# A change to a kernel

A Trainium2 kernel in raw Bass. Each change is traced through the code before it is run; then its result is given, and at the end why.

## The kernel

This version passes the check below. Parts that the changes do not touch are left out, as marked.

~~~python
from contextlib import ExitStack
import concourse.bass as bass
from concourse import mybir
F32 = mybir.dt.float32
F32R = mybir.dt.float32r
BF16 = mybir.dt.bfloat16
I32 = mybir.dt.int32
U32 = mybir.dt.uint32
ALU = mybir.AluOpType
ACT = mybir.ActivationFunctionType
AX = mybir.AxisListType
P = 128
HEADS = 12
ALPHA = 0.35
EPS = 1e-5
FOUR_THIRDS_DOWN = 1.3333332538604736
EXPONENT_BITS = 0x7F800000
HPU = 4
TILE_COLS = 32
PARTS = 3
PRODUCTS = 7
Q_PART = (0, 0, 0, 1, 1, 1, 2)
K_PART = (0, 1, 2, 0, 1, 2, 0)
Q_RUNS = ((0, 3, 0, 0), (3, 3, 1, 0), (6, 1, 2, 0))
K_RUNS = ((0, 3, 0, 1), (3, 3, 0, 1), (6, 1, 0, 0))
LEAD = 7
def decoder_layer(nc, x, emb, qkv_w, qkv_b, proj_w, proj_b, ffn_w1, ffn_b1, ffn_w2, out):
    BATCH, SEQ = x.shape
    C = emb.shape[1]
    F = ffn_w1.shape[0]
    HD = C // HEADS
    SCALE = float(HD) ** -0.5
    CH = C // 2
    CB = C - P
    WIDE = P + 2 * CB
    TT = SEQ // P
    NT = BATCH * TT
    GROUPS = HEADS // HPU
    STACK = PRODUCTS * HD
    ROWS = STACK + PARTS
    KT = TT
    FT = F // P
    UNIT_CH = HPU * HD
    UNITS = BATCH * GROUPS
    BLOCKS = (((0, 0), (0, 1)), ((1, 0), (1, 1)), ((0, 2), (1, 2)))
    QKT = len(BLOCKS)
    qk_parts = nc.dram_tensor("qk_parts", [BATCH, QKT, PARTS, P, SEQ], BF16, kind="Internal").ap()
    out_t = out.rearrange("b (p t) c -> b p t c", p=P)
    with ExitStack() as ctx:
        def sb(name, shape, dt=F32):
            return ctx.enter_context(nc.sbuf_tensor(name, shape, dt))
        def sem(name):
            return ctx.enter_context(nc.semaphore(name))
        ps = ctx.enter_context(nc.psum_tensor("ps", [P, 8, 512], F32))
        ids = sb("ids", [P, NT], I32)
        h = sb("h", [P, NT, C])
        z = sb("z", [P, 2, TT, WIDE])
        stats = sb("stats", [P, NT, 6])
        mv = sb("mv", [P, NT, 2])
        rstd = sb("rstd", [P, NT])
        minus_half = sb("minus_half", [P, TT])
        eps = sb("eps", [P, 1])
        root = sb("root", [P, NT])
        ident = sb("ident", [P, P])
        ident16 = sb("ident16", [P, P], BF16)
        prob = sb("prob", [P, KT, HPU, SEQ])
        def borrow(kt, at, *shape):
            room = prob[:, kt:kt + 2, :, :].rearrange("p k h n -> p (k h n)")
            return room[:, at:at + shape[0] * shape[1]].rearrange("p (a b) -> p a b", a=shape[0])
        wq_nat = borrow(0, 0, QKT, WIDE)
        w1_nat = borrow(0, QKT * WIDE, FT, WIDE)
        wv_nat = borrow(0, (QKT + FT) * WIDE, 2, WIDE)[0:CH]
        wp_nat = borrow(0, (QKT + FT + 2) * WIDE, 2, WIDE)[0:CH]
        qk32, rest = borrow(2, 0, QKT, SEQ), borrow(2, QKT * SEQ, QKT, SEQ)
        a_cur = borrow(0, 0, TT, WIDE)
        hid32 = borrow(0, TT * WIDE, 2, SEQ)
        qkvT = [sb(f"qkvT_{n}", [P, 2, 3 * C], F32R) for n in ("hi", "lo")]
        projT = [sb(f"projT_{n}", [P, 2, C], F32R) for n in ("hi", "lo")]
        w1T = [sb(f"w1T_{n}", [P, 2, F], F32R) for n in ("hi", "lo")]
        w2 = sb("w2", [P, FT, C])
        w2s = [sb(f"w2_{n}", [P, FT, C], F32R) for n in ("hi", "lo")]
        vbias = sb("vbias", [P, C])
        pbias = sb("pbias", [P, C])
        X = [[sb(f"X{i}_{n}", [P, SEQ], F32R) for n in ("hi", "lo", "both")] for i in range(2)]
        b1 = sb("b1", [P, FT])
        qkb = sb("qkb", [P, QKT])
        qkb_s = sb("qkb_s", [P, QKT])
        qk_scale = sb("qk_scale", [P, QKT])
        xT = sb("xT", [P, 2, BATCH * SEQ])
        attn = xT[:, :, :].rearrange("p a (b c) -> p (a b) c", c=UNIT_CH)[:, 0:UNITS * TT, :].rearrange(
            "p (u t) c -> p u t c", u=UNITS)
        xmax_b = sb("xmax_b", [P, 2, BATCH])
        xmax = sb("xmax", [P, 2])
        wmax_p = sb("wmax_p", [P, 2, 2])
        wmax = sb("wmax", [P, 2])
        powers = sb("powers", [P, 2, 2])
        xpow = sb("xpow", [P, 2])
        wpow = sb("wpow", [P, 2])
        raw = sb("raw", [P, 2])
        raw43 = sb("raw43", [P, 2])
        cs = sb("cs", [P, 2])
        inv = sb("inv", [P, 2])
        parts = sb("parts", [P, QKT, PARTS, SEQ], BF16)
        v_all = sb("v_all", [P, BATCH, KT, C])
        QS = [sb(f"QS{g}", [ROWS, HPU, SEQ], BF16) for g in range(GROUPS)]
        KS = [sb(f"KS{g}", [ROWS, HPU, SEQ], BF16) for g in range(GROUPS)]
        VU = [sb(f"VU{g}", [P, KT, HPU, TILE_COLS]) for g in range(GROUPS)]
        negmax = sb("negmax", [P, TT, HPU])
        negrest = sb("negrest", [P, TT, HPU])
        mparts = sb("mparts", [P, TT, PARTS, HPU], BF16)
        mrows = sb("mrows", [PARTS * HPU, SEQ], BF16)
        o_sb = sb("o_sb", [P, SEQ])
        rden = sb("rden", [P, TT, HPU])
        hid = [sb(f"hid_{n}", [P, FT, SEQ], F32R) for n in ("hi", "lo")]
        newton = sb("newton", [P, 3, NT])
        ids_in = sem("ids_in")
        gathered = [sem(f"gathered{b}") for b in range(BATCH)]
        wq_in, wp_in, w1_in, small_in, w2_in = (sem(n) for n in ("wq_in", "wp_in", "w1_in", "small_in", "w2_in"))
        consts = sem("consts")
        stats_done, aggr_done, rstd_steps, z_done = (sem(n) for n in ("stats_done", "aggr_done", "rstd_steps", "z_done"))
        root_done, wv_in = sem("root_done"), sem("wv_in")
        w_hi_done, w_lo_done, bias_added = sem("w_hi_done"), sem("w_lo_done"), sem("bias_added")
        wmax_steps, w2_hi_done, w2_lo_done, doubled = (sem(n) for n in ("wmax_steps", "w2_hi_done", "w2_lo_done", "doubled"))
        turned, untied = sem("turned"), sem("untied")
        xmax_steps, xmax_ready, wmax_ready = (sem(n) for n in ("xmax_steps", "xmax_ready", "wmax_ready"))
        xpow_ready, wpow_ready, cs_steps, w_scaled = (sem(n) for n in ("xpow_ready", "wpow_ready", "cs_steps", "w_scaled"))
        filled = sem("filled")
        qkb_ready = sem("qkb_ready")
        x_hi_done, x_lo_done, qk_mm, qk_taken, v_mm, v_taken = (sem(n) for n in ("x_hi_done", "x_lo_done", "qk_mm", "qk_taken", "v_mm", "v_taken"))
        hi_done, rest_done, mid_done, lo_done = (sem(n) for n in ("hi_done", "rest_done", "mid_done", "lo_done"))
        stored = [sem(f"stored{j}") for j in range(QKT)]
        qk_in = [sem(f"qk_in{g}") for g in range(GROUPS)]
        m_in = [sem(f"m_in{g}") for g in range(GROUPS)]
        vu_ready = sem("vu_ready")
        a_mm, a_read = sem("a_mm"), sem("a_read")
        m_parts, m_turned, m_taken = (sem(n) for n in ("m_parts", "m_turned", "m_taken"))
        b_mm, p_ready = sem("b_mm"), sem("p_ready")
        pv_done = sem("pv_done")
        o_taken, o_turned, rden_ready, attn_ready = (sem(n) for n in ("o_taken", "o_turned", "rden_ready", "attn_ready"))
        a_copied, a_turned, aT_hi, aT_lo, proj_mm, h1_ready = (sem(n) for n in ("a_copied", "a_turned", "aT_hi", "aT_lo", "proj_mm", "h1_ready"))
        stats2, aggr2, eps2, rstd2, z2_done, z_turned, zT_hi, zT_lo = (sem(n) for n in ("stats2", "aggr2", "eps2", "rstd2", "z2_done", "z_turned", "zT_hi", "zT_lo"))
        f1_mm, gelu_done, hid_hi, hid_lo, f2_mm, y_ready, y_out = (sem(n) for n in ("f1_mm", "gelu_done", "hid_hi", "hid_lo", "f2_mm", "y_ready", "y_out"))
        def nat(tile, rows, j, c):
            return tile[0:rows, j, c * P:(c + 1) * P]
        weight_jobs = [(wq_in, 96, [(nat(wq_nat, P, j, c), j * P) for j in range(QKT)], qkvT, c, 0) for c in range(2)]
        weight_jobs += [(wv_in, 16, [(nat(wv_nat, CH, j, c), c * C + j * CH) for c in range(2) for j in range(2)],
                         qkvT, None, 2 * C)]
# ... lines 148 to 151 left out
        JOB_COLS = 3 * P
        def job_views(n):
            _, _, _, dst, c, col = weight_jobs[n]
            bank = ps[:, 4 + n % 4, 0:JOB_COLS]
            if c is None:
                return (bank.rearrange("p (c n) -> p c n", c=2), *(d[:, :, col:col + C] for d in dst))
            return (bank, *(d[:, c, col:col + JOB_COLS] for d in dst))
        WJ = len(weight_jobs)
        PAIRS = HPU // 2
        Q_DMAS = 16 * (len(Q_RUNS) + len(K_RUNS))
        M_DMAS = 16 * PARTS
        EARLY = ((0,) * (QKT + TT), (0,) * (QKT + TT), (0, 0, 0, 0, 0, 1, 1), (3, 3, 3, 2, 2, 2, 2))
        def wait_apart(engine, semaphore, value):
            engine.wait_ge(semaphore, value)
            engine.sem_inc(passed, 1)
        passed = sem("passed")
        block = ctx.enter_context(nc.Block())
        @block.sync
        def _(sp):
            sp.dma_start(ids[:, :].rearrange("p (b t) -> p b t", t=TT), x.rearrange("b (p t) -> p b t", t=TT)).then_inc(ids_in, 16)
            for tile, halves in enumerate(BLOCKS):
                for half, (side, g) in enumerate(halves):
                    row = side * C + g * UNIT_CH
                    sp.dma_start(wq_nat[half * UNIT_CH:(half + 1) * UNIT_CH, tile, 0:C],
                                 qkv_w[row:row + UNIT_CH, :].rearrange("(h d) c -> d h c", d=HD)).then_inc(wq_in, 16)
            sp.dma_start(wv_nat[:, :, 0:C], qkv_w[2 * C:3 * C, :].rearrange("(j p) c -> p j c", p=CH)).then_inc(wv_in, 16)
            sp.dma_start(wp_nat[:, :, 0:C], proj_w.rearrange("(j p) c -> p j c", p=CH)).then_inc(wp_in, 16)
            sp.dma_start(w1_nat[:, :, 0:C], ffn_w1.rearrange("(j p) c -> p j c", p=P)).then_inc(w1_in, 16)
            for tile, halves in enumerate(BLOCKS):
                for half, (side, g) in enumerate(halves):
                    row = side * C + g * UNIT_CH
                    sp.dma_start(qkb[half * UNIT_CH:(half + 1) * UNIT_CH, tile:tile + 1],
                                 qkv_b[row:row + UNIT_CH].rearrange("(h d o) -> d h o", d=HD, o=1),
                                 allow_slow_non_contiguous=True).then_inc(small_in, 16)
            sp.dma_start(vbias[:, :], qkv_b[2 * C:3 * C].rearrange("(a c) -> a c", a=1).broadcast_to([P, C])).then_inc(small_in, 16)
            sp.dma_start(pbias[:, :], proj_b.rearrange("(a c) -> a c", a=1).broadcast_to([P, C])).then_inc(small_in, 16)
            sp.dma_start(b1[:, :], ffn_b1.rearrange("(j p) -> p j", p=P), allow_slow_non_contiguous=True).then_inc(small_in, 16)
            sp.dma_start(w2[:, :, :], ffn_w2.rearrange("(j p) c -> p j c", p=P)).then_inc(w2_in, 16)
            def store_parts(b, tiles=range(QKT)):
                for tile in tiles:
                    sp.wait_ge(lo_done, QKT * b + tile + 1)
                    sp.dma_start(qk_parts[b, tile].rearrange("n r s -> r n s"), parts[:, tile, :, :]).then_inc(stored[tile], 16)
            def load_unit(b, g):
                for to, side, (n, count, first, step) in [(QS[g], 0, run) for run in Q_RUNS] + [(KS[g], 1, run) for run in K_RUNS]:
                    tile, half = next((i, j) for i in range(QKT) for j in range(2) if BLOCKS[i][j] == (side, g))
                    rows = slice(half * UNIT_CH, (half + 1) * UNIT_CH)
                    last = first + (count if step else 1)
                    piece = qk_parts[bass.ds(b, 1), tile, first:last, rows, :].rearrange(
                        "o n (d h) s -> (o n) d (h s)", d=HD).broadcast_to([count, HD, HPU * SEQ])
                    sp.dma_start(to[n * HD:(n + count) * HD, :, :].rearrange("r h s -> r (h s)"), piece).then_inc(qk_in[g], 16)
            store_parts(0, (0, 1))
            sp.wait_ge(filled, 11)
            sp.wait_ge(stored[0], 16)
            sp.wait_ge(stored[1], 16)
            load_unit(0, 0)
            store_parts(0, (2,))
            store_parts(1)
            load_unit(0, 1)
            store_parts(2)
            sp.wait_ge(stored[2], 16)
            load_unit(0, 2)
            store_parts(3)
            for tile in range(QKT):
                sp.wait_ge(stored[tile], 16 * BATCH)
            with sp.Fori(1, BATCH) as b:
                for g in range(GROUPS):
                    sp.wait_ge(b_mm, PAIRS * KT * (GROUPS * (b - 1) + g + 1))
                    load_unit(b, g)
            with sp.Fori(0, BATCH) as b:
                sp.wait_ge(y_ready, 2 + 2 * b + 2)
                sp.dma_start(out_t[bass.ds(b, 1), :, :, :].rearrange("o p t c -> p (o t) c"),
                             h[:, bass.ds(TT * b, TT), :]).then_inc(y_out, 16)
            sp.wait_ge(y_out, 16 * BATCH)
        @block.gpsimd
        def _(gp):
            gp.wait_ge(ids_in, 16)
            def gather(b):
                for t in range(b * TT, (b + 1) * TT):
                    gp.indirect_dma_start(
                        out=h[:, t, :], out_offset=None, in_=emb[:, :],
                        in_offset=bass.IndirectOffsetOnAxis(ap=ids[:, t:t + 1], axis=0),
                    ).then_inc(gathered[b], 16)
            gather(0)
            gp.memset(ident[:, :], 0.0).then_inc(consts, 1)
            gp.memset(ident16[:, :], 0.0).then_inc(consts, 1)
            gp.wait_ge(consts, 2)
            for m in (ident, ident16):
                gp.affine_select(out=m[:, :], in_=m[:, :], compare_op=ALU.not_equal, fill=1.0,
                                 base=0, pattern=[[-1, P]], channel_multiplier=1).then_inc(consts, 1)
            gather(1)
            gather(2)
            gather(3)
            gp.wait_ge(wmax_ready, 1)
            gp.wait_ge(filled, 4)
            gp.tensor_tensor(wpow[:, :], wmax[:, :], powers[:, 1, :], ALU.pow).then_inc(wpow_ready, 1)
            gp.wait_ge(xmax_ready, 1)
            gp.tensor_tensor(xpow[:, :], xmax[:, :], powers[:, 0, :], ALU.pow).then_inc(xpow_ready, 1)
            for n in range(QKT * BATCH):
                tile = n % QKT
                gp.wait_ge(mid_done, n + 1)
                gp.tensor_tensor(parts[:, tile, 2, :], rest[:, tile, :], parts[:, tile, 1, :], ALU.subtract).then_inc(lo_done, 1)
            def copy_v(b, g):
                chs = slice(g * UNIT_CH, (g + 1) * UNIT_CH)
                gp.tensor_tensor(
                    VU[g][:, :, :, 0:HD],
                    v_all[:, bass.ds(b, 1), :, chs].rearrange("p o t (h c) -> p (o t) h c", c=HD),
                    vbias[:, chs].rearrange("p (h c) -> p h c", c=HD).unsqueeze(1).broadcast_to([P, KT, HPU, HD]),
                    ALU.add).then_inc(vu_ready, 1)
            gp.wait_ge(v_taken, TT * BATCH)
            gp.wait_ge(filled, 17)
            for g in range(GROUPS):
                copy_v(0, g)
            gp.wait_ge(z_done, 2 * NT)
            gp.tensor_tensor(h[:, :, :], h[:, :, :], pbias[:, :].unsqueeze(1).broadcast_to([P, NT, C]),
                             ALU.add).then_inc(bias_added, 1)
            gp.wait_ge(w2_in, 16)
            gp.tensor_copy(w2s[0][:, :, :], w2[:, :, :]).then_inc(w2_hi_done, 1)
            gp.wait_ge(w2_hi_done, 1)
            gp.tensor_tensor(w2s[1][:, :, :], w2[:, :, :], w2s[0][:, :, :].bitcast(F32), ALU.subtract).then_inc(w2_lo_done, 1)
            with gp.Fori(1, BATCH) as b:
                for g in range(GROUPS):
                    gp.wait_ge(pv_done, KT + KT * (GROUPS * (b - 1) + g + 1))
                    copy_v(b, g)
            def rstd_of(b):
                wait_apart(gp, aggr2, TT * b + TT)
                gp.tensor_scalar(rstd[:, 0:TT], mv[:, 0:TT, 1], EPS, None, ALU.add).then_inc(eps2, 1)
                gp.wait_ge(eps2, b + 1)
                gp.tensor_tensor(rstd[:, 0:TT], rstd[:, 0:TT], minus_half[:, 0:TT], ALU.pow).then_inc(rstd2, 1)
# ... lines 280 to 284 left out
        def _(act):
            def roots(b):
                here = slice(b * TT, (b + 1) * TT)
                act.wait_ge(aggr_done, TT * (b + 1))
                act.activation(root[:, here], mv[:, here, 1], ACT.Sqrt, bias=eps[:, 0:1]).then_inc(root_done, 1)
            act.wait_ge(filled, 1)
            for n in range(WJ):
# ... lines 292 to 295 left out
            for b in range(BATCH):
                if b + 1 < BATCH:
                    roots(b + 1)
                for k in (2 * b, 2 * b + 1):
                    act.wait_ge(turned, WJ + k + 1)
                    act.activation(xT[:, k % 2, b * SEQ:(b + 1) * SEQ], ps[:, k % 4, :], ACT.Copy).then_inc(untied, 1)
            act.wait_ge(qkb_ready, 1)
            act.wait_ge(filled, 17)
            def smooth_hi(b):
                if b >= 2:
                    act.wait_ge(v_mm, TT * (b - 1))
                for c, to in ((0, X[b % 2][0]), (1, X[b % 2][2])):
                    act.activation(to[:, :], xT[:, c, b * SEQ:(b + 1) * SEQ], ACT.Copy,
                                   scale=inv[:, c:c + 1]).then_inc(x_hi_done, 1)
            def max_rows(b, g, first=False):
                act.wait_ge(m_turned, GROUPS * b + g + 1)
                if not first:
                    before = (b, g - 1) if g else (b - 1, GROUPS - 1)
                    act.wait_ge(m_in[before[1]], M_DMAS * (before[0] + 1))
                act.activation(mrows[:, :], ps[0:PARTS * HPU, 7, :].bitcast(BF16)[:, 0:SEQ],
                               ACT.Copy).then_inc(m_taken, 1)
                act.wait_ge(m_taken, GROUPS * b + g + 1)
                for n in range(PARTS):
                    act.dma_start(QS[g][STACK + n:STACK + n + 1, :, :], mrows[n * HPU:(n + 1) * HPU, :]).then_inc(m_in[g], 16)
            def qkv_out(b, first=False):
                for tile in range(QKT):
                    act.wait_ge(qk_mm, QKT * b + tile + 1)
                    if not first:
                        act.wait_ge(lo_done, QKT * (b - 1) + tile + 1)
                        act.wait_ge(stored[tile], 16 * b)
                    act.activation(qk32[:, tile, :], ps[:, 2 + tile, :], ACT.Identity, bias=qkb_s[:, tile:tile + 1],
                                   scale=qk_scale[:, tile:tile + 1]).then_inc(qk_taken, 1)
                    act.activation(parts[:, tile, 0, :], ps[:, 2 + tile, :], ACT.Identity, bias=qkb_s[:, tile:tile + 1],
                                   scale=qk_scale[:, tile:tile + 1]).then_inc(hi_done, 1)
                for t in range(TT):
                    act.wait_ge(v_mm, TT * b + t + 1)
                    act.activation(v_all[:, b, t, :], ps[:, 5 + t % 3, 0:C], ACT.Copy).then_inc(v_taken, 1)
            act.wait_ge(cs_steps, 5)
            smooth_hi(0)
            for b in range(BATCH):
                if b + 1 < BATCH:
                    smooth_hi(b + 1)
                qkv_out(b, first=b == 0)
            max_rows(0, 0, first=True)
            def exps(step, kt):
                for pair in range(PAIRS):
                    act.wait_ge(b_mm, PAIRS * step + pair + 1)
                    if pair == 0:
                        act.wait_ge(pv_done, step + 1)
                    act.activation(prob[:, kt, 2 * pair:2 * pair + 2, :],
                                   ps[:, 2 + 2 * pair:4 + 2 * pair, :], ACT.Exp).then_inc(p_ready, 1)
            def out_copy(unit):
                act.wait_ge(pv_done, KT + KT * (unit + 1))
                act.wait_ge(o_turned, 1 + unit)
                act.activation(o_sb[:, :], ps[:, 6, :], ACT.Copy).then_inc(o_taken, 1)
            exps(0, 0)
            def unit_exps(b, g, last=False):
                unit = GROUPS * b + g
                exps(KT * unit + 1, 1)
                exps(KT * unit + 2, 2)
                if not last:
                    nb, ng = (b, g + 1) if g + 1 < GROUPS else (b + 1, 0)
                    max_rows(nb, ng)
                exps(KT * unit + 3, 3)
                if not last:
                    exps(KT * unit + 4, 0)
                out_copy(unit)
# ... lines 363 to 367 left out
            def copy_attn(b):
                rows = attn[:, bass.ds(GROUPS * b, GROUPS), :, :].rearrange("p g t c -> p t g c")
                act.activation(a_cur[:, :, 0:P].rearrange("p t (g c) -> p t g c", g=2), rows[:, :, 0:2, :],
                               ACT.Copy).then_inc(a_copied, 1)
                act.activation(a_cur[:, :, P:WIDE].rearrange("p t (g c) -> p t g c", g=2),
                               rows[:, :, 2:3, :].broadcast_to([P, TT, 2, CB]), ACT.Copy).then_inc(a_copied, 1)
            def high(b, buffer, ready, done):
                for c, to in ((0, buffer[0]), (1, buffer[2])):
                    act.wait_ge(ready, 2 * b + c + 1)
                    act.activation(to[:, :], ps[:, c, :], ACT.Copy).then_inc(done, 1)
            def gelus(b):
                for m in range(FT):
                    act.wait_ge(f1_mm, FT * b + m + 1)
                    act.wait_ge(hid_lo, FT * b + m + 1)
                    act.activation(hid32[:, m % 2, :], ps[:, 4 + m % 2, :], ACT.Gelu, bias=b1[:, m:m + 1]).then_inc(gelu_done, 1)
            def act_batch(b, last=False):
                high(b + 1, X[0], a_turned, aT_hi)
                gelus(b)
                if not last:
                    copy_attn(b + 2)
                high(b + 1, X[1], z_turned, zT_hi)
# ... lines 389 to 398 left out
        def _(dve):
# ... lines 400 to 414 left out
            for tile, loaded, count in ((wq_nat, wq_in, 96), (wv_nat, wv_in, 16), (wp_nat, wp_in, 16), (w1_nat, w1_in, 16)):
                dve.wait_ge(loaded, count)
                dve.tensor_copy(tile[:, :, C:WIDE], tile[:, :, P:C]).then_inc(doubled, 1)
            def normal(to, rows, t, done):
                dve.tensor_scalar(to[:, 0:P], rows[:, 0:P], mv[:, t, 0:1], rstd[:, t:t + 1],
                                  ALU.subtract, ALU.mult).then_inc(done, 1)
                dve.tensor_scalar(to[:, P:WIDE].rearrange("p (a c) -> p a c", a=2),
                                  rows[:, P:C].unsqueeze(1).broadcast_to([P, 2, CB]), mv[:, t, 0:1], rstd[:, t:t + 1],
                                  ALU.subtract, ALU.mult).then_inc(done, 1)
            def low_weights(n):
                bank, hi, lo = job_views(n)
                dve.wait_ge(w_hi_done, n + 1)
                if n < 2:
                    dve.tensor_reduce(wmax_p[:, 0, n:n + 1], bank, AX.X, ALU.max,
                                      apply_absolute_value=True).then_inc(wmax_steps, 1)
                if n == 2:
                    dve.tensor_reduce(wmax_p[:, 1, :], bank, AX.X, ALU.max,
                                      apply_absolute_value=True).then_inc(wmax_steps, 1)
                dve.tensor_tensor(lo, bank, hi.bitcast(F32), ALU.subtract).then_inc(w_lo_done, 1)
            def largest(b):
                dve.wait_ge(untied, 2 * (b + 1))
                dve.tensor_reduce(xmax_b[:, :, b], xT[:, :, b * SEQ:(b + 1) * SEQ], AX.X, ALU.max,
                                  apply_absolute_value=True).then_inc(xmax_steps, 1)
            for n in range(WJ):
                low_weights(n)
            for b in range(BATCH):
# ... lines 441 to 464 left out
                if b == 0:
                    dve.wait_ge(wmax_steps, 3)
                    dve.tensor_tensor(wmax[:, :], wmax_p[:, 0, :], wmax_p[:, 1, :], ALU.max).then_inc(wmax_ready, 1)
                    dve.wait_ge(small_in, 16 * 9)
                    dve.tensor_tensor(qkb_s[:, :], qkb[:, :], qk_scale[:, :], ALU.mult).then_inc(qkb_ready, 1)
                else:
                    largest(b - 1)
# ... lines 472 to 485 left out
            def row_maximum(n, head, t):
                dve.wait_ge(a_mm, n + 1)
                dve.tensor_reduce(negmax[:, t, head:head + 1], ps[:, t % 2, :], AX.X, ALU.max,
                                  negate=True).then_inc(a_read, 1)
            def split_maximum(unit):
                dve.wait_ge(a_read, HPU * TT * (unit + 1))
                if not (isinstance(unit, int) and unit == 0):
                    dve.wait_ge(m_turned, unit)
                dve.tensor_copy(mparts[:, :, 0, :], negmax[:, :, :]).then_inc(m_parts, 1)
                dve.wait_ge(m_parts, 4 * unit + 1)
                dve.tensor_tensor(negrest[:, :, :], negmax[:, :, :], mparts[:, :, 0, :], ALU.subtract).then_inc(m_parts, 1)
                dve.wait_ge(m_parts, 4 * unit + 2)
                dve.tensor_copy(mparts[:, :, 1, :], negrest[:, :, :]).then_inc(m_parts, 1)
                dve.wait_ge(m_parts, 4 * unit + 3)
                dve.tensor_tensor(mparts[:, :, 2, :], negrest[:, :, :], mparts[:, :, 1, :], ALU.subtract).then_inc(m_parts, 1)
            def smooth_lo(b):
                hi, lo, both = X[b % 2]
                tokens = slice(b * SEQ, (b + 1) * SEQ)
                dve.wait_ge(x_hi_done, 2 * b + 1)
                dve.scalar_tensor_tensor(lo[:, :], xT[:, 0, tokens], inv[:, 0:1], hi[:, :].bitcast(F32),
                                         ALU.mult, ALU.subtract).then_inc(x_lo_done, 1)
                dve.wait_ge(x_hi_done, 2 * b + 2)
                dve.scalar_tensor_tensor(both[CB:P, :], xT[CB:P, 1, tokens], inv[CB:P, 1:2],
                                         both[CB:P, :].bitcast(F32), ALU.mult, ALU.subtract).then_inc(x_lo_done, 1)
            for c in range(2):
                for part in qkvT:
                    dve.tensor_scalar(part[:, c, :], part[:, c, :].bitcast(F32), cs[:, c:c + 1], None,
                                      ALU.mult).then_inc(w_scaled, 1)
                if c == 0:
                    smooth_lo(0)
            def split(b, tile):
                n = QKT * b + tile + 1
                dve.wait_ge(qk_taken, n)
                dve.wait_ge(hi_done, n)
                dve.tensor_tensor(rest[:, tile, :], qk32[:, tile, :], parts[:, tile, 0, :], ALU.subtract).then_inc(rest_done, 1)
                dve.wait_ge(rest_done, n)
                dve.tensor_copy(parts[:, tile, 1, :], rest[:, tile, :]).then_inc(mid_done, 1)
            def chunk_maximum(chunk):
                for t in range(TT):
                    row_maximum(TT * chunk + t, chunk % HPU, t)
            def early_maxima(n, count):
                for i in range(n, n + count):
                    row_maximum(i, i // TT % HPU, i % TT)
                    if i == HPU * TT - 1:
                        split_maximum(0)
                return n + count
            early = 0
            for b in range(BATCH):
                if b + 1 < BATCH:
                    smooth_lo(b + 1)
                for tile in range(QKT):
                    split(b, tile)
                    early = early_maxima(early, EARLY[b][tile])
                early = early_maxima(early, sum(EARLY[b][QKT:]))
            early_maxima(early, LEAD * TT - early)
            def normalise(unit):
                o = ps[:, 7, :].rearrange("p (t h c) -> p t h c", t=TT, h=HPU)
                dve.wait_ge(o_turned, 1 + unit + 1)
                dve.reciprocal(rden[:, :, :], o[:, :, :, HD:HD + 1].rearrange("p t h o -> p t (h o)")).then_inc(rden_ready, 1)
                dve.wait_ge(rden_ready, unit + 1)
                dve.tensor_tensor(
                    attn[:, bass.ds(unit, 1), :, :].rearrange("p o t (h d) -> p (o t) h d", d=HD), o[:, :, :, 0:HD],
                    rden[:, :, :].unsqueeze(3).broadcast_to([P, TT, HPU, HD]), ALU.mult).then_inc(attn_ready, 1)
# ... lines 549 to 556 left out
            normalise(UNITS - 1)
            def low(b, buffer, hi_done, done):
                hi, lo, both = buffer
                dve.wait_ge(hi_done, 2 * b + 1)
                dve.tensor_tensor(lo[:, :], ps[:, 0, :], hi[:, :].bitcast(F32), ALU.subtract).then_inc(done, 1)
                dve.wait_ge(hi_done, 2 * b + 2)
                dve.tensor_tensor(both[CB:P, :], ps[CB:P, 1, :], both[CB:P, :].bitcast(F32),
                                  ALU.subtract).then_inc(done, 1)
            def residual_and_norm(b):
                for i in range(2):
                    rows = h[:, bass.ds(TT * b + 2 * i, 2), :]
                    dve.wait_ge(proj_mm, 2 * b + i + 1)
                    dve.tensor_tensor(rows, ps[:, 2 + i, :].rearrange("p (t c) -> p t c", t=2)[:, :, 0:C], rows,
                                      ALU.add).then_inc(h1_ready, 1)
                wait_apart(dve, h1_ready, 2 * b + 2)
# ... lines 572 to 579 left out
            def split_hidden(b):
                for m in range(FT):
                    dve.wait_ge(gelu_done, FT * b + m + 1)
                    dve.tensor_copy(hid[0][:, m, :], hid32[:, m % 2, :]).then_inc(hid_hi, 1)
                    dve.wait_ge(hid_hi, FT * b + m + 1)
                    dve.tensor_tensor(hid[1][:, m, :], hid32[:, m % 2, :], hid[0][:, m, :].bitcast(F32),
                                      ALU.subtract).then_inc(hid_lo, 1)
            def result(b, i):
                rows = h[:, bass.ds(TT * b + 2 * i, 2), :]
                dve.wait_ge(f2_mm, 2 * b + i + 1)
                dve.tensor_tensor(rows, ps[:, 6 + i, :].rearrange("p (t c) -> p t c", t=2)[:, :, 0:C], rows,
                                  ALU.add).then_inc(y_ready, 1)
            dve.wait_ge(bias_added, 1)
# ... lines 593 to 606 left out
        def _(pe):
# ... lines 608 to 622 left out
            for b in range(BATCH):
                pe.wait_ge(z_done, 2 * TT * (b + 1))
                for c in range(2):
# ... lines 626 to 628 left out
                    for t in range(TT):
                        last = pe.transpose(ps[:, k % 4, t * P:(t + 1) * P],
                                            z[:, b % 2, t, c * P:(c + 1) * P], ident[:, :])
                    last.then_inc(turned, 1)
            def scores_for_max(b, g, head, chunk, tiles, first=False):
                if head == 0 and 0 in tiles:
                    pe.wait_ge(qk_in[g], Q_DMAS * (b + 1))
                for t in tiles:
                    if not (first and t < 2):
                        pe.wait_ge(a_read, TT * chunk + t - 1)
                    mm(ps[:, t % 2, :], QS[g][0:STACK, head, t * P:(t + 1) * P], KS[g][0:STACK, head, :],
                       start=True, stop=True).then_inc(a_mm, 1)
            def turn_max(unit):
                pe.wait_ge(m_parts, 4 * unit + 4)
                pe.wait_ge(attn_ready, 1 if isinstance(unit, int) and unit == 0 else unit)
                for t in range(TT):
                    last = pe.transpose(ps[0:PARTS * HPU, 7, :].bitcast(BF16)[:, t * P:(t + 1) * P],
                                        mparts[:, t, :, :].rearrange("p a h -> p (a h)"), ident16[:, :])
                last.then_inc(m_turned, 1)
            def scores(b, g, kt, step, pairs=range(PAIRS), first=False):
                if kt == 0 and 0 in pairs:
                    pe.wait_ge(m_in[g], M_DMAS * (b + 1))
                for pair in pairs:
                    if not first:
                        pe.wait_ge(p_ready, PAIRS * (step - 1) + pair + 1)
                    for head in (2 * pair, 2 * pair + 1):
                        last = mm(ps[:, 2 + head, :], KS[g][:, head, kt * P:(kt + 1) * P], QS[g][:, head, :],
                                  start=True, stop=True)
                    last.then_inc(b_mm, 1)
            def weigh(unit, g, kt, first=False):
                pe.wait_ge(p_ready, PAIRS * (KT * unit + kt + 1))
                if kt == 0:
                    pe.wait_ge(vu_ready, unit + 1)
                    pe.wait_ge(o_taken, unit)
                for head in range(HPU):
                    last = mm(ps[head * TILE_COLS:(head + 1) * TILE_COLS, 6, :], VU[g][:, kt, head, :],
                              prob[:, kt, head, :], start=kt == 0, stop=kt == KT - 1)
                last.then_inc(pv_done, 1)
            def turn_out(unit, final=False):
                pe.wait_ge(o_taken, unit + 1)
                pe.wait_ge(m_taken, unit + 2 - final)
                pe.wait_ge(attn_ready, 1 + unit)
                for t in range(TT):
                    last = pe.transpose(ps[:, 7, t * P:(t + 1) * P], o_sb[:, t * P:(t + 1) * P], ident[:, :])
                last.then_inc(o_turned, 1)
            def at(b, g, steps):
                return b + (g + steps) // GROUPS, (g + steps) % GROUPS
            def chunk(b, g, ahead, tiles=range(TT), first=False):
                nb, ng = at(b, g, ahead // HPU)
                if isinstance(nb, int) and nb >= BATCH:
                    return
                scores_for_max(nb, ng, ahead % HPU, HPU * (GROUPS * b + g) + ahead, tiles, first)
# ... lines 681 to 693 left out
            def unit_steps(b, g):
                unit = GROUPS * b + g
                final = isinstance(b, int) and unit == UNITS - 1
                for kt in range(1, KT):
                    step(b, g, kt)
                if not final:
                    nb, ng = at(b, g, 1)
                    step(nb, ng, 0)
                turn_out(unit, final)
            WX = ((0, 0, 0), (0, 0, 1), (1, 0, 0), (0, 1, 2), (1, 1, 2))
            pe.wait_ge(untied, 2 * BATCH)
            pe.wait_ge(w_lo_done, WJ)
            def early_banks(n, count):
                for i in range(n, n + count):
                    chunk(0, 0, i // TT, (i % TT,), first=i < TT)
                return n + count
            early = 0
            for b in range(BATCH):
                for tile in range(QKT):
                    if b:
                        pe.wait_ge(hi_done, QKT * (b - 1) + tile + 1)
                    cols = slice(tile * P, (tile + 1) * P)
                    for i, (w, c, n) in enumerate(WX):
                        if tile == 0 and i in (0, 1, 3):
                            if b == 0:
                                pe.wait_ge(w_scaled, (1, 2, None, 4)[i])
                            pe.wait_ge(x_hi_done, 2 * b + 1) if i == 0 else pe.wait_ge(x_lo_done, 2 * b + (i + 1) // 2)
                        last = mm(ps[:, 2 + tile, :], qkvT[w][:, c, cols], X[b % 2][n][:, :],
                                  start=i == 0, stop=i == 4)
                    last.then_inc(qk_mm, 1)
                    early = early_banks(early, EARLY[b][tile])
                for t in range(TT):
                    n = TT * b + t
                    if n >= 3:
                        before = n - 3 if t >= 3 else TT * (b - 1) + (t if t else 3)
                        pe.wait_ge(v_taken, before + 1)
                    tok = slice(t * P, (t + 1) * P)
                    for i, (w, c, x_part) in enumerate(WX):
                        last = mm(ps[:, 5 + t % 3, 0:C], X[b % 2][x_part][:, tok], qkvT[w][:, c, 2 * C:3 * C],
                                  start=i == 0, stop=i == 4)
                    last.then_inc(v_mm, 1)
                    early = early_banks(early, EARLY[b][QKT + t])
            pe.wait_ge(v_taken, TT * (BATCH - 1) + 3)
            turn_max(0)
            early_banks(early, LEAD * TT - early)
            pe.wait_ge(hi_done, QKT * BATCH)
            pe.wait_ge(v_taken, TT * BATCH)
            pe.wait_ge(filled, 11)
            scores(0, 0, 0, 0, first=True)
            step(0, 0, 0)
            with pe.Fori(0, BATCH - 1) as b:
                for g in range(GROUPS):
                    unit_steps(b, g)
            for g in range(GROUPS):
                unit_steps(BATCH - 1, g)
            def turn(rows, done):
                for c in range(2):
                    for t in range(TT):
                        last = pe.transpose(ps[:, c, t * P:(t + 1) * P], rows[:, t, c * P:(c + 1) * P], ident[:, :])
                    last.then_inc(done, 1)
            def turn_attn(b):
                pe.wait_ge(a_copied, 2 * b + 2)
                if not (isinstance(b, int) and b == 0):
                    pe.wait_ge(zT_lo, 2 * b)
                turn(a_cur, a_turned)
            def turn_z(b):
                pe.wait_ge(z2_done, 2 * TT * (b + 1))
                turn(z[:, 0, :, :], z_turned)
            def project(b):
                pe.wait_ge(aT_lo, 2 * b + 2)
                for t in range(TT):
                    for i, (w, c, n) in enumerate(WX):
                        last = mm(ps[:, 2 + t // 2, (t % 2) * 256:(t % 2) * 256 + C],
                                  X[0][n][:, t * P:(t + 1) * P], projT[w][:, c, :], start=i == 0, stop=i == 4)
                    if t % 2:
                        last.then_inc(proj_mm, 1)
            def ffn1(b):
                pe.wait_ge(zT_lo, 2 * b + 2)
                for m in range(FT):
                    if m >= 2:
                        pe.wait_ge(gelu_done, FT * b + m - 1)
                    for i, (w, c, n) in enumerate(WX):
                        last = mm(ps[:, 4 + m % 2, :], w1T[w][:, c, m * P:(m + 1) * P], X[1][n][:, :],
                                  start=i == 0, stop=i == 4)
                    last.then_inc(f1_mm, 1)
            def ffn2(b):
                pe.wait_ge(hid_lo, 2 + FT * (b + 1))
                pe.wait_ge(y_ready, 2 + 2 * b)
                for t in range(TT):
                    for w, n in ((0, 0), (0, 1), (1, 0)):
                        for m in range(FT):
                            last = mm(ps[:, 6 + t // 2, (t % 2) * 256:(t % 2) * 256 + C],
                                      hid[n][:, m, t * P:(t + 1) * P], w2s[w][:, m, :],
                                      start=m + n + w == 0, stop=m == FT - 1 and w == 1)
                    if t % 2:
                        last.then_inc(f2_mm, 1)
# ... lines 790 to 801 left out
_INS = ['x', 'L0_tok_weight', 'L0_attn_qkv_weight', 'L0_attn_qkv_bias', 'L0_attn_proj_weight', 'L0_attn_proj_bias',
        'L0_ffn_in_weight', 'L0_ffn_in_bias', 'L0_ffn_out_weight']
def kernel(**inputs):
# ... lines 805 to 810 left out
    for name in _INS:
        a = _np.ascontiguousarray(inputs[name])
        arrays[f"in_{name}_dram"] = a
        args.append(nc.dram_tensor(f"in_{name}_dram", a.shape, _mybir.dt.from_np(a.dtype), kind="ExternalInput").ap())
    shape = (*inputs['x'].shape, inputs['L0_tok_weight'].shape[1])
    args.append(nc.dram_tensor("out_0_dram", shape, _mybir.dt.float32, kind="ExternalOutput").ap())
# ... lines 817 to 820 left out
~~~

## The check

Each version is built for the chip and then run in the instruction-level simulator with its race detector on. The run must end, and the outputs must be finite and agree with the reference within bounds. A version can fail by a data race, a semaphore race, a deadlock, NaN or inf, wrong values, a read of memory that it has not written, or a refusal by the build. The simulator fills memory that was never written with NaN and refuses most reads of bytes that still belong to an earlier tile. The race detector takes semaphore waits and drains, with what follows from them, as order. Queue order serves between TensorE's matmuls and transposes, except in the row-tile case below; on another engine it does not order a compute instruction's write after an earlier compute instruction's read, whatever the distance. It also counts as data races, when nothing orders them, two engines on one PSUM bank and 32-partition quadrant, reads included; two matmuls from different row tiles of one tiling mode into one bank and quadrant; and two Pool instructions in which different Q7 cores both read or both write the same 16 partitions, the cores being counted from each operand's start partition. A wait on an engine's compute instruction covers its earlier compute instructions. Most reads of SBUF or PSUM bytes last written under another tensor's name are refused, padding included.

## Change 1, to the kernel above

~~~diff
--- before.py
+++ after.py
@@ -72,8 +72,6 @@
         wv_nat = borrow(0, (QKT + FT) * WIDE, 2, WIDE)[0:CH]
         wp_nat = borrow(0, (QKT + FT + 2) * WIDE, 2, WIDE)[0:CH]
         qk32, rest = borrow(2, 0, QKT, SEQ), borrow(2, QKT * SEQ, QKT, SEQ)
-        a_cur = borrow(0, 0, TT, WIDE)
-        hid32 = borrow(0, TT * WIDE, 2, SEQ)
         qkvT = [sb(f"qkvT_{n}", [P, 2, 3 * C], F32R) for n in ("hi", "lo")]
         projT = [sb(f"projT_{n}", [P, 2, C], F32R) for n in ("hi", "lo")]
         w1T = [sb(f"w1T_{n}", [P, 2, F], F32R) for n in ("hi", "lo")]
@@ -100,7 +98,10 @@
         raw43 = sb("raw43", [P, 2])
         cs = sb("cs", [P, 2])
         inv = sb("inv", [P, 2])
-        parts = sb("parts", [P, QKT, PARTS, SEQ], BF16)
+        parts = sb("parts", [P, 2, QKT, PARTS, SEQ], BF16)
+        room = parts[:, :, :, :, :].rearrange("p a b c n -> p (a b c n)").bitcast(F32)
+        a_cur = room[:, 0:TT * WIDE].rearrange("p (t c) -> p t c", t=TT)
+        hid32 = room[:, TT * WIDE:TT * WIDE + 2 * SEQ].rearrange("p (m n) -> p m n", m=2)
         v_all = sb("v_all", [P, BATCH, KT, C])
         QS = [sb(f"QS{g}", [ROWS, HPU, SEQ], BF16) for g in range(GROUPS)]
         KS = [sb(f"KS{g}", [ROWS, HPU, SEQ], BF16) for g in range(GROUPS)]
@@ -109,7 +110,7 @@
         negrest = sb("negrest", [P, TT, HPU])
         mparts = sb("mparts", [P, TT, PARTS, HPU], BF16)
         mrows = sb("mrows", [PARTS * HPU, SEQ], BF16)
-        o_sb = sb("o_sb", [P, SEQ])
+        o_sb = z[:, 1, 0:2, :].rearrange("p t c -> p (t c)")
         rden = sb("rden", [P, TT, HPU])
         hid = [sb(f"hid_{n}", [P, FT, SEQ], F32R) for n in ("hi", "lo")]
         newton = sb("newton", [P, 3, NT])
@@ -190,7 +191,7 @@
             def store_parts(b, tiles=range(QKT)):
                 for tile in tiles:
                     sp.wait_ge(lo_done, QKT * b + tile + 1)
-                    sp.dma_start(qk_parts[b, tile].rearrange("n r s -> r n s"), parts[:, tile, :, :]).then_inc(stored[tile], 16)
+                    sp.dma_start(qk_parts[b, tile].rearrange("n r s -> r n s"), parts[:, b % 2, tile, :, :]).then_inc(stored[tile], 16)
             def load_unit(b, g):
                 for to, side, (n, count, first, step) in [(QS[g], 0, run) for run in Q_RUNS] + [(KS[g], 1, run) for run in K_RUNS]:
                     tile, half = next((i, j) for i in range(QKT) for j in range(2) if BLOCKS[i][j] == (side, g))
@@ -247,9 +248,9 @@
             gp.wait_ge(xmax_ready, 1)
             gp.tensor_tensor(xpow[:, :], xmax[:, :], powers[:, 0, :], ALU.pow).then_inc(xpow_ready, 1)
             for n in range(QKT * BATCH):
-                tile = n % QKT
+                b, tile = n // QKT, n % QKT
                 gp.wait_ge(mid_done, n + 1)
-                gp.tensor_tensor(parts[:, tile, 2, :], rest[:, tile, :], parts[:, tile, 1, :], ALU.subtract).then_inc(lo_done, 1)
+                gp.tensor_tensor(parts[:, b % 2, tile, 2, :], rest[:, tile, :], parts[:, b % 2, tile, 1, :], ALU.subtract).then_inc(lo_done, 1)
             def copy_v(b, g):
                 chs = slice(g * UNIT_CH, (g + 1) * UNIT_CH)
                 gp.tensor_tensor(
@@ -322,10 +323,11 @@
                     act.wait_ge(qk_mm, QKT * b + tile + 1)
                     if not first:
                         act.wait_ge(lo_done, QKT * (b - 1) + tile + 1)
-                        act.wait_ge(stored[tile], 16 * b)
+                    if b >= 2:
+                        act.wait_ge(stored[tile], 16 * (b - 1))
                     act.activation(qk32[:, tile, :], ps[:, 2 + tile, :], ACT.Identity, bias=qkb_s[:, tile:tile + 1],
                                    scale=qk_scale[:, tile:tile + 1]).then_inc(qk_taken, 1)
-                    act.activation(parts[:, tile, 0, :], ps[:, 2 + tile, :], ACT.Identity, bias=qkb_s[:, tile:tile + 1],
+                    act.activation(parts[:, b % 2, tile, 0, :], ps[:, 2 + tile, :], ACT.Identity, bias=qkb_s[:, tile:tile + 1],
                                    scale=qk_scale[:, tile:tile + 1]).then_inc(hi_done, 1)
                 for t in range(TT):
                     act.wait_ge(v_mm, TT * b + t + 1)
@@ -517,9 +519,9 @@
                 n = QKT * b + tile + 1
                 dve.wait_ge(qk_taken, n)
                 dve.wait_ge(hi_done, n)
-                dve.tensor_tensor(rest[:, tile, :], qk32[:, tile, :], parts[:, tile, 0, :], ALU.subtract).then_inc(rest_done, 1)
+                dve.tensor_tensor(rest[:, tile, :], qk32[:, tile, :], parts[:, b % 2, tile, 0, :], ALU.subtract).then_inc(rest_done, 1)
                 dve.wait_ge(rest_done, n)
-                dve.tensor_copy(parts[:, tile, 1, :], rest[:, tile, :]).then_inc(mid_done, 1)
+                dve.tensor_copy(parts[:, b % 2, tile, 1, :], rest[:, tile, :]).then_inc(mid_done, 1)
             def chunk_maximum(chunk):
                 for t in range(TT):
                     row_maximum(TT * chunk + t, chunk % HPU, t)
@@ -707,7 +709,7 @@
                 for i in range(n, n + count):
                     chunk(0, 0, i // TT, (i % TT,), first=i < TT)
                 return n + count
-            early = 0
+            early, due = 0, 0
             for b in range(BATCH):
                 for tile in range(QKT):
                     if b:
@@ -721,7 +723,7 @@
                         last = mm(ps[:, 2 + tile, :], qkvT[w][:, c, cols], X[b % 2][n][:, :],
                                   start=i == 0, stop=i == 4)
                     last.then_inc(qk_mm, 1)
-                    early = early_banks(early, EARLY[b][tile])
+                    early, due = early_banks(early, due), EARLY[b][tile]
                 for t in range(TT):
                     n = TT * b + t
                     if n >= 3:
@@ -732,7 +734,7 @@
                         last = mm(ps[:, 5 + t % 3, 0:C], X[b % 2][x_part][:, tok], qkvT[w][:, c, 2 * C:3 * C],
                                   start=i == 0, stop=i == 4)
                     last.then_inc(v_mm, 1)
-                    early = early_banks(early, EARLY[b][QKT + t])
+                    early, due = early_banks(early, due), EARLY[b][QKT + t]
             pe.wait_ge(v_taken, TT * (BATCH - 1) + 3)
             turn_max(0)
             early_banks(early, LEAD * TT - early)
~~~

### Trace

1. Hunks in order.
   - The `a_cur` and `hid32` borrows from `prob` go.
   - `parts` gains a slot dimension: [P, 2, QKT, PARTS, SEQ] in BF16. `room` is its F32 view, and `a_cur` and `hid32` lie in it.
   - `o_sb` becomes a view of `z[:, 1, 0:2, :]`.
   - `store_parts` reads slot `b % 2`.
   - Pool's subtract uses slot `b % 2`.
   - `qkv_out`: the wait `stored[tile]` ≥ 16·b becomes 16·(b−1), only for b ≥ 2. The hi write goes to slot `b % 2`.
   - `split` uses slot `b % 2`.
   - Tensor queue: `due` delays each early group of score banks by one place.

2. Shapes and space. The 384-column bank split into two runs of C gives C = 192. So WIDE = 256, HD = 16, QKT = 3, TT = 4, SEQ = 512.
   - `room` has 9216 / 2 = 4608 floats. `a_cur` takes 0–1023 and `hid32` 1024–2047, so both lie in slot 0, and the bytes are 4-byte aligned.
   - `z[:, 1, 0:2, :]` is 2·256 = 512 contiguous floats, which fits `o_sb`.
   - F is not printed. With F = 768 (FT = 6) the bytes per partition are as follows. Tensors from `ids` through `ident16` take 21,972, `prob` 32,768, the weights with `w2` 38,400, the two bias rows 1,536, and `X` 12,288. `b1` and the `qkb` trio take 60, `xT` 16,384, small statistics 128, `parts` 18,432, and `v_all` 12,288. `QS` with `KS` takes 24,576, `VU` 6,144, the maxima with `mrows` and `rden` 1,312, `hid` 24,576, and `newton` 192.
   - The sum is 211,056, against about 212,992 (208 KiB). About 1.9 KB remains, so small-tensor padding still fits. A smaller F leaves more.

3. Does `o_sb` in `z` slot 1 collide with the early transposes? Those of batches 1 and 3 read `z[:, b % 2]`. Before any `out_copy`, the Activation queue passed `act.wait_ge(turned, WJ + k + 1)` for k = 7, which covers every earlier transpose. The printed later users read `z[:, 0, :, :]`. `residual_and_norm` is partly left out, so its writes are not judged. The reuse of `o_sb` from unit to unit keeps `act.wait_ge(o_turned, 1 + unit)`.

4. Do `a_cur` and `hid32` overwrite live `parts`? Slot 0 is last read by the stores of batch 2. SP waits `sp.wait_ge(stored[tile], 16 * BATCH)` for each tile before the loads of batch 1. Those loads feed `qk_in`, then `b_mm`, `p_ready` and `attn_ready`, all long before attention rows can be complete. A total of 64 needs every store, so the count is unambiguous there. The reads are also under the name `parts`, which wrote them. This place holds.

5. Does the delay on the tensor queue deadlock? EARLY sums to 0, 0, 2, 18.
   - The last `due` (2) is dropped before `turn_max(0)`, so 18 banks are issued there. `split_maximum(0)` needs 16 (`HPU * TT`), so it is reached. The remaining 10 of 28 follow from `LEAD * TT - early`.
   - Batch 2 ends with Vector needing `a_mm` ≥ 2. Bank 0 comes after t = 3, and bank 1 after tile 0 of batch 3. That tile waits `hi_done` ≥ 7 and the batch-3 `x_lo_done`, which Vector issued at the start of its batch 2.
   - In batch 3, banks 2–4 follow tile 1 and need `a_read` ≥ 3, that is bank 2 read after `split(3, 0)`, whose `qk_mm` 10 has been issued. Banks 5–7 follow tile 2 in the same way. No cycle appears.

6. Now `stored[2]`. SP's order is: stores of batch 0 tiles 0 and 1; waits `stored[0]`, `stored[1]` ≥ 16; `load_unit(0, 0)`; `store_parts(0, (2,))`; `store_parts(1)`; `load_unit(0, 1)`; `store_parts(2)`; `sp.wait_ge(stored[2], 16)`. Between store (0, 2) and store (1, 2) SP waits only `lo_done` ≥ 4, 5, 6.
   Before the change, `lo_done` 6 required Activation's batch-1 write of tile 2, which stood behind `stored[2]` ≥ 16. Each store therefore finished before the next on its semaphore was issued.

7. Can something else now order store (0, 2) before store (1, 2)? The chain for `lo_done` 6 is: Pool waits `mid_done` 6, Vector waits `qk_taken` and `hi_done` 6, Activation at b = 1 waits `qk_mm` 6 and `lo_done` 3. The new `if b >= 2` skips `stored` at b = 1. The tensor queue waits `hi_done`, `x_hi_done` and `x_lo_done`. None includes `stored[2]`, so both DMAs may be in flight on one semaphore.

8. Does the shared queue close it? Both come from SP. The Trainium skill's DMA page says completion is not FIFO per issuing engine. It also warns that when two in-flight DMAs share a semaphore, the later one's early increments can fill the count the earlier one's wait expects. So at b = 2, `act.wait_ge(stored[tile], 16 * (b - 1))` for tile 2, value 16, can be met by increments of store (1, 2) while store (0, 2) still reads slot 0. The activation into `parts[:, 0, 2, 0, :]` then has no sure order after that read.

9. Is it only tile 2? For tile 0, SP's own wait of 16 separates stores 0 and 1. Store (2, 0) waits `lo_done` 7, which rests on `stored[0]` ≥ 16, not 32. Stores 1 and 2 of tile 0 may thus overlap, and the b = 3 wait for 32 is ambiguous too; tile 1 is the same.
   SP's `sp.wait_ge(stored[2], 16)` before `load_unit(0, 2)` now follows up to three stores on that semaphore, so the load may read `qk_parts[0, 2]` before it has all landed.

10. Weighing. Space, views, the reuse of `z` and `parts`, and the delayed banks hold on the printed lines. The fault is the lost one-at-a-time rule on `stored`: several waits can be met by different DMAs' increments, by structure rather than by chance of timing. The resulting data race on `parts` and a stale load are consequences of that ambiguous wait. A semaphore race on `stored[2]` is therefore the forecast first report, ahead of a data race.

Verdict before the run: it fails with a semaphore race (chance of passing: 12 in 100).

### Result

The version failed with a semaphore race.

~~~text
SemaphoreRace: Activation (I-524) waits for semaphore $147 stored2 >= 16, which can be met by SP (I-86) (incremented it to 16) and also by SP (I-92) (incremented it to 32): on hardware the wait may pass after either.
~~~

## Trying a fix

Step 8 found this: `stored2` is `stored[2]`, 16 is Activation's wait at b = 2, I-86 is store (0, 2), I-92 store (1, 2). One repair is one semaphore per slot and tile; that also cures step 9's waits.

~~~diff
--- before.py
+++ after.py
@@ -130,5 +130,5 @@
         x_hi_done, x_lo_done, qk_mm, qk_taken, v_mm, v_taken = (sem(n) for n in ("x_hi_done", "x_lo_done", "qk_mm", "qk_taken", "v_mm", "v_taken"))
         hi_done, rest_done, mid_done, lo_done = (sem(n) for n in ("hi_done", "rest_done", "mid_done", "lo_done"))
-        stored = [sem(f"stored{j}") for j in range(QKT)]
+        stored = [sem(f"stored{j}") for j in range(2 * QKT)]
         qk_in = [sem(f"qk_in{g}") for g in range(GROUPS)]
         m_in = [sem(f"m_in{g}") for g in range(GROUPS)]
@@ -192,5 +192,5 @@
                 for tile in tiles:
                     sp.wait_ge(lo_done, QKT * b + tile + 1)
-                    sp.dma_start(qk_parts[b, tile].rearrange("n r s -> r n s"), parts[:, b % 2, tile, :, :]).then_inc(stored[tile], 16)
+                    sp.dma_start(qk_parts[b, tile].rearrange("n r s -> r n s"), parts[:, b % 2, tile, :, :]).then_inc(stored[QKT * (b % 2) + tile], 16)
             def load_unit(b, g):
                 for to, side, (n, count, first, step) in [(QS[g], 0, run) for run in Q_RUNS] + [(KS[g], 1, run) for run in K_RUNS]:
@@ -213,6 +213,6 @@
             load_unit(0, 2)
             store_parts(3)
-            for tile in range(QKT):
-                sp.wait_ge(stored[tile], 16 * BATCH)
+            for landed in stored:
+                sp.wait_ge(landed, 16 * (BATCH // 2))
             with sp.Fori(1, BATCH) as b:
                 for g in range(GROUPS):
@@ -325,5 +325,5 @@
                         act.wait_ge(lo_done, QKT * (b - 1) + tile + 1)
                     if b >= 2:
-                        act.wait_ge(stored[tile], 16 * (b - 1))
+                        act.wait_ge(stored[QKT * (b % 2) + tile], 16 * (b // 2))
                     act.activation(qk32[:, tile, :], ps[:, 2 + tile, :], ACT.Identity, bias=qkb_s[:, tile:tile + 1],
                                    scale=qk_scale[:, tile:tile + 1]).then_inc(qk_taken, 1)
~~~

Each semaphore now counts two stores, of batches b and b + 2. The second is issued after `lo_done`, which rests on Activation's wait for the first, so 16 names one store and 32 names both. SP's early waits of 16 keep their indices, which are slot 0. The risks are three more semaphores, a use of `stored` in a left-out line, and a fault in the new views of `parts` and `z` that this message hid. No printed line shows one. Chance of passing: 84 in 100.

The patched version passed the check.

The run confirms that six semaphores, one per slot and tile, remove the ambiguous waits under this check; the patched version was not run on a chip. The patch cures the fault. One semaphore per slot and tile is not the only repair: SP could instead wait for each store before it issues the next on that semaphore, but then the two could not be in flight together. Both slots, the new views and the delayed banks stay, and no store waits for more than before; it gives up only three more semaphores. No other printed place needs mending.

## Why change 1 failed

A wait for a count below the total names the stores it counts only if the next store on that semaphore is ordered after that wait or after the increments that it counted. In the first kernel `act.wait_ge(stored[tile], 16 * b)` at b = 1 supplied this.

A chip can be harmed too. The Trainium skill's DMA page says that two DMAs in flight on one semaphore can fill the count early, so Activation may overwrite slot 0 while it is read.

The trace in hindsight. The forecast was right; steps 6 to 8 decided it. Step 5 is false in its counts: "EARLY sums to 0, 0, 2, 18" should end in 17 (3·3 + 4·2). After the dropped 2, 17 banks precede `turn_max(0)`, not "18", and 11 follow, not "10 of 28". The 16 needed are still reached. Step 2 assumed F; its sum, 211,056, recounts. Step 3 left `residual_and_norm` open. The patched version keeps those lines and passes, which settles space, `o_sb` and the delayed banks under the check. Step 9's further faults, tiles 0 and 1 and SP's `stored[2]` wait, are gone there, since each slot has its own semaphores.

To carry over. When a buffer written out by DMA gains a second slot and the reuse wait moves back a trip, check whether two stores can now be in flight on one semaphore; if so, no count short of all the stores that may then be in flight tells which has landed.
